# A change to a kernel

A Trainium2 kernel in Tile. Each change is traced through the code before it is run; then its result is given, and at the end why.

## The inputs

From the reference program:

~~~python
kernel_name = 'mk_flamingo_gated_d2_seqx_r4_c6ae40'
~~~

The reference program's inputs, by name, type and shape:

~~~text
x: float32 [16, 128, 512]
ctx_512: float32 [16, 128, 128]
g_xattn: float32 [2]
g_ffn: float32 [2]
L0_xattn_Wq: float32 [2048, 512]
L0_xattn_w_kc_q: float32 [16, 128, 384]
L0_xattn_w_kc_kv: float32 [16, 128, 128]
L0_xattn_W_qr: float32 [16, 384, 64]
L0_xattn_W_kr: float32 [16, 128, 64]
L0_xattn_Wo: float32 [512, 2048]
L0_ffn_Wr: float32 [512, 8]
L0_ffn_br: float32 [8]
L0_ffn_W1: float32 [512, 2048]
L0_ffn_b1: float32 [2048]
L0_ffn_W2: float32 [2048, 512]
L0_ffn_b2: float32 [512]
L0_ffn_A1: float32 [8, 16, 512]
L0_ffn_B1: float32 [8, 2048, 16]
L0_ffn_A2: float32 [8, 16, 2048]
L0_ffn_B2: float32 [8, 512, 16]
L1_xattn_Wq: float32 [512, 512]
L1_xattn_Wkv_expand: float32 [1024, 128]
L1_xattn_Wout: float32 [512, 512]
L1_ffn_U: float32 [8, 512, 64]
L1_ffn_V: float32 [8, 64, 512]
L1_ffn_W1: float32 [512, 512]
L1_ffn_b1: float32 [512]
L1_ffn_W2: float32 [512, 8]
L1_ffn_b2: float32 [8]
~~~

## The kernel

This version passes the check below. Parts that the changes do not touch are left out, as marked.

~~~python
from contextlib import ExitStack
import concourse.bass as bass
import concourse.tile as tile
from concourse import mybir
from concourse.bass import ts
from concourse.masks import make_causal_mask, make_identity
from concourse._compat import with_exitstack
F32 = mybir.dt.float32
AF = mybir.ActivationFunctionType
ALU = mybir.AluOpType
AX = mybir.AxisListType
PSUM = bass.MemoryType.PSUM
P = 128
NB = 16
D = 512
ND = D // P
GB = 4
NG = NB // GB
GT = GB * P
H = 16
NPAIR = H // 2
R = 64
QC = 3
FF = 2048
NF = FF // P
# ... lines 26 to 28 left out
HD = 32
K2 = 8
BK = 32
NK = P // BK
AHEAD = 2
R2 = 64
EPS = 1e-5
MASKED = -3.4028234663852886e38
# ... lines 37 to 46 left out
):
    nc = tc.nc
    const = ctx.enter_context(tc.tile_pool(name="const", bufs=1))
    xp = ctx.enter_context(tc.tile_pool(name="xp", bufs=1))
    wp = ctx.enter_context(tc.tile_pool(name="wp", bufs=1))
    lnp = ctx.enter_context(tc.tile_pool(name="lnp", bufs=2))
    ps_mm = ctx.enter_context(tc.tile_pool(name="ps_mm", bufs=4, space=PSUM))
    ps_tr = ctx.enter_context(tc.tile_pool(name="ps_tr", bufs=2, space=PSUM))
    ps_acc = ctx.enter_context(tc.tile_pool(name="ps_acc", bufs=2, space=PSUM))
    def mm_tile(name):
        return ps_mm.tile([P, 512], F32, tag="mm", name=name)
    def tr_tile(name):
        return ps_tr.tile([P, 512], F32, tag="tr", name=name)
    def acc_tile(name):
        return ps_acc.tile([P, 512], F32, tag="acc", name=name)
    flip = [0]
    def evacuate(dst, src):
        flip[0] ^= 1
        if flip[0]:
            nc.vector.tensor_copy(dst, src)
        else:
            nc.scalar.copy(dst, src)
    ident = const.tile([P, P], F32, name="ident")
    make_identity(nc, ident)
    mv1 = const.tile([P, NB, 2], F32, name="mv1")
    rstd1 = const.tile([P, NB], F32, name="rstd1")
    eps_t = const.tile([P, 1], F32, name="eps_t")
# ... lines 74 to 77 left out
    xt = []
# ... lines 79 to 82 left out
    gate_x = [gates[:, i : i + 1] for i in range(2)]
    gate_f = [gates[:, 2 + i : 3 + i] for i in range(2)]
    cos_sb = const.tile([P, P], F32, name="cos_sb")
    sin_sb = const.tile([P, P], F32, name="sin_sb")
    wkr_sb = wp.tile([P, H * R], F32, tag="w4", name="wkr_sb")
    fq = wp.tile([P, ND, H * R], F32, tag="w16", name="fq")
    fo = wp.tile([P, H, D], F32, tag="w32a", name="fo")
# ... lines 90 to 93 left out
    mw2_sb = const.tile([P, ND, K2], F32, name="mw2_sb")
    mb1_sb = const.tile([P, ND], F32, name="mb1_sb")
    mb2_sb = const.tile([P, K2], F32, name="mb2_sb")
    def layernorm_T(layer, g):
        n = f"{layer}_{g}"
        xnT = lnp.tile([P, ND, GT], F32, tag="xnT", name=f"xnT_{n}", bufs=1)
        mv = lnp.tile([P, GB, 2], F32, tag="mv", name=f"mv_{n}")
        for i in range(GB):
            st = lnp.tile([P, 6], F32, tag="st", name=f"st_{n}_{i}")
# ... lines 103 to 108 left out
            xn = lnp.tile([P, D], F32, tag="xn", name=f"xn_{n}_{i}")
# ... lines 110 to 118 left out
    ordered = [False]
    def matmul(*args, **kw):
        ins = nc.tensor.matmul(*args, **kw)
        if ordered[0]:
            tc.keep_in_program_order(ins)
    def transpose(*args):
        ins = nc.tensor.transpose(*args)
        if ordered[0]:
            tc.keep_in_program_order(ins)
    def send(dst, src):
        ins = nc.sync.dma_start(out=dst, in_=src)
        if ordered[0]:
            tc.keep_in_program_order(ins)
    def residual(b, ps, gate):
        nc.vector.scalar_tensor_tensor(xt[b], ps, gate, xt[b], ALU.mult, ALU.add)
    def exp_normalised(small, src, dst, n):
        nmx = small.tile([P, 4], F32, tag="nmx", name=f"nmx_{n}")
        nc.vector.tensor_reduce(
            nmx, src.rearrange("p (i l) -> p i l", l=P), AX.X, ALU.max, negate=True
        )
        den = small.tile([P, 4], F32, tag="den", name=f"den_{n}")
        for i in range(4):
            nc.scalar.activation(
                dst[:, ts(i, P)], src[:, ts(i, P)], AF.Exp,
                bias=nmx[:, i : i + 1], accum_out=den[:, i : i + 1],
            )
        rden = small.tile([P, 4], F32, tag="rden", name=f"rden_{n}")
        nc.vector.reciprocal(rden, den)
        d3 = dst.rearrange("p (i l) -> p i l", l=P)
        nc.gpsimd.tensor_tensor(
            d3, d3, rden.unsqueeze(2).to_broadcast([P, 4, P]), ALU.mult
        )
    with tc.tile_pool(name="a0", bufs=2) as ap, tc.tile_pool(name="a0s", bufs=3) as sp:
        def load_kv(g):
            kv = ap.tile([P, GB, P], F32, tag="kv", name=f"kv_{g}", bufs=1)
# ... lines 154 to 194 left out
        with tc.tile_pool(name="fold", bufs=3, side="right") as fp:
# ... lines 196 to 254 left out
            kvT_0 = ap.tile([P, GT], F32, tag="kvT", name="kvT_0", bufs=1)
# ... lines 256 to 269 left out
        rp = right_pools.enter_context(tc.tile_pool(name="a0r", bufs=2, side="right"))
# ... lines 271 to 285 left out
        for t, src in (
            (wr_sb, f_wr.rearrange("(c p) e -> p c e", p=P)),
            (br_sb, f_br.partition_broadcast(P)),
            (bias1_sb, f_b1.rearrange("(c p) -> p c", p=P)),
            (bias2_sb, f_b2.partition_broadcast(P)),
            (mw2_sb, m_w2.rearrange("(c p) e -> p c e", p=P)),
# ... lines 292 to 298 left out
                st = lnp.tile([P, 6], F32, tag="st", name=f"st_a0_{g}_{i}")
# ... lines 300 to 304 left out
            xnT = lnp.tile([P, ND, GT], F32, tag="xnT", name=f"xnT_a0_{g}", bufs=1)
# ... lines 306 to 308 left out
            xn = lnp.tile([P, D], F32, tag="xn", name=f"xn_a0_{g}_{i}")
# ... lines 310 to 317 left out
        def latents(g):
            tr = acc_tile(f"kvtr_{g}")
            for i in range(GB):
                transpose(tr[:, ts(i, P)], roped[g][:, i, :], ident)
            kvT = ap.tile([P, GT], F32, tag="kvT", name=f"kvT_{g}", bufs=1)
            evacuate(kvT, tr)
            roped[g] = roped[g], kvT
        roped, normal = {0: (kvr_0, kvT_0)}, {}
        k_r, q_r = {0: k_0}, {0: q_0}
        ebs, eTs, cxs = {}, {}, {}
        def score(b):
            g, i = divmod(b, GB)
            scores = [mm_tile(f"s_ps{b}_{t}") for t in range(4)]
            for p in range(NPAIR):
                for j in range(2):
                    rows = slice(j * R, (j + 1) * R)
                    matmul(
                        scores[p // 4 * 2 + j][:, ts(p % 4, P)],
                        q_r[g][p][rows, ts(i, P)], k_r[g][p][rows, ts(i, P)],
                        start=True, stop=True,
                    )
            eb = rp.tile([P, H, P], F32, tag="eb", name=f"eb_{b}")
            eTs[b] = rp.tile([P, H, P], F32, tag="eT", name=f"eT_{b}")
            for t in range(4):
                e = ap.tile([P, 4 * P], F32, tag="e", name=f"e_{b}_{t}", bufs=3)
                exp_normalised(sp, scores[t], e, f"a0_{b}_{t}")
                nc.vector.transpose(
                    eb[:, 4 * t : 4 * t + 4, :], e.rearrange("p (n l) -> p n l", l=P)
                )
            ebs[b] = eb
        def carry(b):
            for q in range(NK):
                for k in range(NK):
                    send(eTs[b][ts(k, BK), :, ts(q, BK)], ebs[b][ts(q, BK), :, ts(k, BK)])
# ... lines 352 to 364 left out
        def project(b):
            y_ps = acc_tile(f"y_ps{b}")
            for t in range(4):
                for n in range(4):
                    h = 8 * (t // 2) + 2 * n + t % 2
                    matmul(
                        y_ps, cxs[b][t][:, ts(n, P)], fo[:, h, :],
                        start=(t == 0 and n == 0), stop=(t == 3 and n == 3),
                    )
            residual(b, y_ps, gate_x[0])
# ... lines 375 to 378 left out
        def load_quarters(u):
            q = op.tile([P, 4, 2, P], F32, tag="wo", name=f"quarters_{u}")
            if u < NF // 2:
                near, far = ts(u, P), ts(u + NF // 2, P)
                for n, (half, cols) in enumerate(((0, near), (1, near), (1, far), (0, far))):
                    rows = slice(half * 2 * P, (half + 1) * 2 * P)
                    send(q[:, n], f_w1[rows, cols].rearrange("(c p) f -> p c f", p=P))
            else:
                for n in range(2):
                    rows = slice((u - NF // 2 + n * NF // 2) * P, (u - NF // 2 + n * NF // 2 + 1) * P)
# ... lines 389 to 430 left out
        ordered[0] = True
        for s in range(AHEAD):
            score(s)
        for p in range(NPAIR):
            fold_outward(p, *outward[p])
            if p + 4 < NPAIR:
                outward.append(load_outward(p + 4))
            if p == 3:
                carry(0)
        for s in range(NB + AHEAD):
            b = s - AHEAD
# ... lines 442 to 444 left out
            if AHEAD <= s < NB:
                score(s)
            if s == NB + AHEAD - 1:
                right_pools.close()
                wf_pool = tc.tile_pool(name="wf", bufs=1, side="right")
                wf = wf_pool.__enter__()
# ... lines 451 to 464 stand in the diff
                for i in range(2):
                    normalise(g, s % GB * 2 - 4 + i)
            if b >= 0:
                project(b)
            if 0 < s < NB:
                carry(s)
            for _ in range(0 if s < AHEAD else 2 if s % GB < 2 else 1):
                combine_next()
            if g < NG:
                if s % GB == 0:
                    kv_next = load_kv(g)
                elif s % GB == 1:
                    roped[g] = rope(g, kv_next)
                    deviations(g)
                elif s % GB == 3:
                    k_r[g], q_r[g] = [], []
# ... lines 481 to 490 stand in the diff
    nc.vector.tensor_tensor(b2_d, b2_sb[:, : D // 2], b2_sb[:, D // 2 :], ALU.subtract)
    downs = []
    def load_down():
        n = len(downs)
        if n == 7 * NG:
            return
        w = ring2[:, n % 3]
        downs.append(w)
        near, far = f_w2[: FF // 2], f_w2[FF // 2 :]
        src = (
            near[:, lo], w2_kept[1], far[:, lo], w2_kept[2], w2_kept[0], far[:, hi],
            w2_kept[3],
        )[n % 7]
        if n % 7 in (0, 2, 5):
            src = src.rearrange("(c p) d -> p c d", p=P)
        send(w, src)
    for _ in range(3):
# ... lines 508 to 510 left out
    def measure(g):
# ... lines 512 to 514 left out
        for i in range(GB):
            st = lnp.tile([P, 6], F32, tag="st", name=f"st_f0_{g}_{i}")
# ... lines 517 to 520 left out
        nc.vector.reciprocal(q.rstd, q.rstd)
        return q
    def standardise(q, part):
        g = q.g
        if part == 0:
            q.xnT = lnp.tile([P, ND, GT], F32, tag="xnT", name=f"xnT_f0_{g}", bufs=1)
        for i in range(2 * part, 2 * part + 2):
            xn = lnp.tile([P, D], F32, tag="xn", name=f"xn_f0_{g}_{i}")
            nc.vector.tensor_scalar(
                xn, xt[g * GB + i], q.mv[:, i, 0:1], q.rstd[:, i : i + 1],
                ALU.subtract, ALU.mult,
            )
            tr = tr_tile(f"xtr_f0_{g}_{i}")
            for c in range(ND):
                transpose(tr[:, ts(c, P)], xn[:, ts(c, P)], ident)
            evacuate(q.xnT[:, :, ts(i, P)], tr.rearrange("p (c t) -> p c t", t=P))
    def moments1(b):
        st = lnp.tile([P, 6], F32, tag="st", name=f"st_a1_{b}")
        nc.vector.bn_stats(st, xt[b])
        nc.vector.bn_aggr(mv1[:, b, :], st)
# ... lines 541 to 555 stand in the diff
        for i in range(GB):
            for c in range(ND):
                matmul(
                    r_ps[:, ts(i, E)], xnT[:, c, ts(i, P)], wr_sb[:, c, :],
                    start=(c == 0), stop=(c == ND - 1),
                )
        def small(name, w=E):
            shape = [P, GB, w] if w > 1 else [P, GB]
            return sp.tile(shape, F32, tag=name, name=f"{name}_{g}")
        def per_token(v):
            return v.unsqueeze(2).to_broadcast([P, GB, E])
        pr = small("pr")
        nc.vector.tensor_tensor(
            pr, r_ps[:, : GB * E].rearrange("p (i e) -> p i e", e=E),
            br_sb.unsqueeze(1).to_broadcast([P, GB, E]), ALU.add,
        )
        top = small("top", 1)
        nc.vector.tensor_reduce(top, pr, AX.X, ALU.max)
        nc.vector.tensor_tensor(pr, pr, per_token(top), ALU.subtract)
        nc.scalar.activation(pr, pr, AF.Exp)
# ... lines 576 to 580 left out
        for k in range(2):
# ... lines 582 to 588 left out
            first = small(f"first{k}", 1)
# ... lines 590 to 595 left out
        q.ratio, q.first, q.both = small("ratio", 1), small("gw0", 1), small("gws", 1)
# ... lines 597 to 599 left out
        nc.vector.tensor_scalar(q.both, q.both, gate_f[0], None, ALU.mult)
        nc.vector.tensor_scalar(q.first, w_k[0], gate_f[0], None, ALU.mult)
        q.sel = sel_k
    def spread(q):
        g = q.g
        q.selT = []
        for what in range(3):
            wide = tp.tile([P, GB * E, ER], F32, tag="t", name=f"wide_{g}_{what}")
            if what < 2:
                src = q.sel[what].rearrange("p i e -> p (i e)")
                nc.gpsimd.tensor_copy(
                    wide, src.unsqueeze(2).to_broadcast([P, GB * E, ER])
                )
            else:
                nc.gpsimd.tensor_copy(
                    wide.rearrange("p (i e) r -> p i (e r)", e=E),
                    q.ratio.unsqueeze(2).to_broadcast([P, GB, P]),
                )
            wide = wide.rearrange("p (i e) r -> p i (e r)", e=E)
# ... lines 619 to 625 stand in the diff
        t_ps = tr_tile(f"t_ps{g}")
        for c in range(ND):
            matmul(
                t_ps, a1_sb[:, c, :], q.xnT[:, c, :], start=(c == 0), stop=(c == ND - 1)
# ... lines 630 to 636 stand in the diff
            q.t1.append(t)
    def quarter_tokens(q):
        g, xnT = q.g, q.xnT
# ... lines 640 to 646 stand in the diff
        nc.gpsimd.tensor_tensor(t_3, b22, b12, ALU.subtract)
        nc.vector.tensor_tensor(t_4, b21, t_2, ALU.subtract)
        q.rhs = [b11, b21, t_4, t_1, t_2, t_3, b22]
    def up_pair(q, m):
        g = q.g
        w = ups.pop((g, m))
        far = m + NF // 2
        bias, bias_f = bias1_sb[:, m : m + 1], bias1_sb[:, far : far + 1]
        ps = [tr_tile(f"hs_ps{g}_{m}_{n}") for n in range(2)]
        ps += [mm_tile(f"ht_ps{g}_{m}_{n}") for n in range(2)]
        def product(bank, cols, n):
            dst = ps[bank][:, cols]
            for c in range(2):
# ... lines 660 to 666 stand in the diff
        base_f = tp.tile([P, GT], F32, tag="t", name=f"base_{g}_{far}")
        p1, u2, u3, u4 = part("p1"), part("u2"), part("u3"), part("u4")
        nc.scalar.copy(p1, product(0, lo, 0))
        biased_sum(base[:, lo], product(1, lo, 1), bias, p1)
        nc.vector.tensor_tensor(u2, product(2, lo, 4), p1, ALU.add)
        nc.vector.tensor_tensor(u3, product(0, hi, 5), u2, ALU.add)
        p5 = product(1, hi, 3)
        nc.vector.tensor_tensor(u4, p5, u2, ALU.add)
        biased_sum(base_f[:, hi], p5, bias_f, u3)
        biased_sum(base[:, hi], product(2, hi, 6), bias, u4)
# ... lines 677 to 679 left out
        elif g + 1 < NG:
            load_up(g + 1, m + 2 - NF // 2)
        return base, base_f
    def adapt_pair(q, m, bases):
        g = q.g
        if m == 0:
            q.near = fp.tile([P, NF // 2, 2, half], F32, tag="near", name=f"near_{g}")
# ... lines 687 to 689 left out
        for j, base in enumerate(bases):
            f = m + j * NF // 2
            second = tp.tile([P, GT], F32, tag="t", name=f"a_{g}_{f}")
            for k, a in ((1, second), (0, base)):
                l_ps = mm_tile(f"l_ps{g}_{f}_{k}")
                matmul(l_ps, b1_sb[:, ts(f, P)], q.t1[k], start=True, stop=True)
                nc.vector.tensor_tensor(a, l_ps, base, ALU.add)
                nc.scalar.activation(a, a, AF.Gelu_apprx_tanh)
            nc.vector.tensor_tensor(second, second, q.ratioT, ALU.mult)
            mix = (q.near, q.far)[j][:, m].rearrange("p h t -> p (h t)")
            nc.gpsimd.tensor_tensor(mix, base, second, ALU.add)
            acts.append((f, (base, second)))
        a11, a21, a22 = q.near[:, m, 0], q.near[:, m, 1], q.far[:, m, 1]
        nc.gpsimd.tensor_tensor(s3[:, m], a11, a21, ALU.subtract)
        nc.gpsimd.tensor_tensor(a21, a21, a22, ALU.add)
        nc.gpsimd.tensor_tensor(q.s2[:, m], a21, a11, ALU.subtract)
        return acts
    def adapt(q, m, acts):
        if m == 0:
            q.t2_ps = [acc_tile(f"t2_ps{q.g}_{k}") for k in range(2)]
        for f, act in acts:
            for k in range(2):
                matmul(
                    q.t2_ps[k], a2_sb[:, f, :], act[k],
                    start=(f == 0), stop=(f == NF - 1),
# ... lines 715 to 729 stand in the diff
             q.far[:, :, 1])[n]
# ... lines 731 to 737 stand in the diff
                matmul(
                    dst, a[:, c, ts(i, P)], w[:, c, :],
                    start=(c == 0), stop=(c == NF // 2 - 1 and extra is None),
                )
            if extra is not None:
                t = 2 * extra[0] + i
                matmul(dst, q.t2[:, ts(t, P)], extra[1], start=False, stop=True)
        if n == 2:
            a12 = q.far[:, :, 0]
            nc.gpsimd.tensor_tensor(a12, a12, q.s2, ALU.subtract)
        targets = (
            ((0, lo), (0, hi), (1, lo), (1, hi)), ((0, hi), (1, lo), (1, hi)), ((0, lo),),
            ((1, lo), (1, hi)), ((0, hi), (1, hi)), ((0, hi),), ((1, lo),),
        )[n]
        for i in range(2):
            for h, cols in targets:
                t = 2 * h + i
                dst = xt[g * GB + t][:, cols]
                nc.vector.scalar_tensor_tensor(
                    dst, y_ps[:, ts(i, half)], q.first[:, t : t + 1], dst,
                    ALU.mult, ALU.add,
                )
        load_down()
    def bias_out(q):
        for i in range(GB):
            b = q.g * GB + i
# ... lines 764 to 775 stand in the diff
            if g == 0 and m == 0:
                spread(q)
            if held is not None:
                adapt(q, m - 1, held)
            held = adapt_pair(q, m, bases)
# ... lines 781 to 804 stand in the diff
            elif n == 3:
                route(nxt)
                quarter_tokens(nxt)
# ... lines 808 to 1100 stand in the diff
        np.float32(10000.0), np.arange(0, P, 2, dtype=np.float32) / np.float32(P)
    )
    freqs = np.arange(P, dtype=np.float32)[:, None] * inv.astype(np.float32)[None, :]
# ... lines 1104 to 1106 left out
def kernel(**inputs):
# ... lines 1108 to 1112 left out
    arrays = {
        "x": a["x"],
        "kvc": a["ctx_512"],
# ... lines 1116 to 1147 left out
    for name, v in arrays.items():
        v = np.ascontiguousarray(v)
        sent[f"in_{name}"] = v
        aps.append(
            nc.dram_tensor(
# ... lines 1153 to 1155 left out
    aps.append(nc.dram_tensor("out_0", (NB, P, D), F32, kind="ExternalOutput").ap())
# ... lines 1157 to 1160 left out
~~~

## The check

Each version is built for the chip and then run in the instruction-level simulator with its race detector on. The run must end, and the outputs must be finite and agree with the reference within bounds. A version can fail by a data race, a semaphore race, a deadlock, NaN or inf, wrong values, a read of memory that it has not written, or a refusal by the build. The simulator fills memory that was never written with NaN and refuses most reads of bytes that still belong to an earlier tile. Tile gives a tile its slot at its first write; tiles of one tag take their slots in the order in which the code first writes them, while other ready work may be reordered; a deadlock over slots is found when the kernel is built.

## Change 1, to the kernel above

~~~diff
--- before.py
+++ after.py
@@ -451,14 +451,12 @@
                 a1_sb = wf.tile([P, ND, E * ER], F32, name="a1_sb")
                 b1_sb = wf.tile([P, FF], F32, name="b1_sb")
                 a2_sb = wf.tile([P, NF, E * ER], F32, name="a2_sb")
-                b2_sb = wf.tile([P, D], F32, name="b2_sb")
                 send(a1_sb, f_a1T.rearrange("(c p) r -> p c r", p=P))
                 ring1 = wp.tile([P, 2, FF], F32, tag="w16", name="ring1")
                 for m in range(2):
                     load_up(0, m)
                 send(b1_sb, f_b1T)
                 send(a2_sb, f_a2T.rearrange("(c p) r -> p c r", p=P))
-                send(b2_sb, f_b2T)
             if g < NG and s % GB == 2:
                 latents(g)
             if g < NG and s % GB >= 2:
@@ -481,10 +479,16 @@
                     keys_and_queries(g, range(NPAIR))
     half = GT // 2
     lo, hi = slice(0, half), slice(half, GT)
-    pool0 = ExitStack()
-    fp = pool0.enter_context(tc.tile_pool(name="f0", bufs=1))
-    tp = pool0.enter_context(tc.tile_pool(name="f0t", bufs=8))
-    sp = pool0.enter_context(tc.tile_pool(name="f0s", bufs=1))
+    fp_pool = tc.tile_pool(name="f0", bufs=1)
+    fp = fp_pool.__enter__()
+    up_pools = ExitStack()
+    fh = up_pools.enter_context(tc.tile_pool(name="f0h", bufs=1, side="right"))
+    tp = up_pools.enter_context(tc.tile_pool(name="f0t", bufs=8, side="right"))
+    sp = fp
+    b2_sb = fp.tile([P, D], F32, name="b2_sb")
+    send(b2_sb, f_b2T)
+    akv_sb = wp.tile([P, 2 * D], F32, tag="w4", name="akv_sb")
+    send(akv_sb, a_wkvT)
     ring2 = wp.tile([P, 4, NF // 2, D // 2], F32, tag="w32a", name="ring2")
     s3 = ring2[:, 3]
     b2_d = fp.tile([P, D // 2], F32, name="b2_d")
@@ -541,15 +545,6 @@
     def deviations1(bs):
         nc.scalar.activation(rstd1[:, bs], mv1[:, bs, 1], AF.Sqrt, bias=eps_t)
         nc.vector.reciprocal(rstd1[:, bs], rstd1[:, bs])
-    def tokens1(b, dst):
-        xn = lnp.tile([P, D], F32, tag="xn", name=f"xn_a1_{b}")
-        nc.vector.tensor_scalar(
-            xn, xt[b], mv1[:, b, 0:1], rstd1[:, b : b + 1], ALU.subtract, ALU.mult
-        )
-        tr = tr_tile(f"xtr_a1_{b}")
-        for c in range(ND):
-            transpose(tr[:, ts(c, P)], xn[:, ts(c, P)], ident)
-        evacuate(dst[:, :, ts(b % GB, P)], tr.rearrange("p (c t) -> p c t", t=P))
     def route(q):
         g, xnT = q.g, q.xnT
         r_ps = mm_tile(f"r_ps{g}")
@@ -619,7 +614,7 @@
             tr = tr_tile(f"seltr_{g}_{what}")
             for i in range(GB):
                 transpose(tr[:, ts(i, P)], wide[:, i, :], ident)
-            t = fp.tile([P, GT], F32, tag=f"selT{what}", name=f"selT_{g}_{what}")
+            t = fh.tile([P, GT], F32, tag=f"selT{what}", name=f"selT_{g}_{what}")
             evacuate(t, tr)
             q.selT.append(t)
         q.ratioT = q.selT[2]
@@ -630,7 +625,7 @@
             )
         q.t1 = []
         for k in range(2):
-            t = fp.tile([P, GT], F32, tag=f"t1_{k}", name=f"t1_{g}_{k}")
+            t = fh.tile([P, GT], F32, tag=f"t1_{k}", name=f"t1_{g}_{k}")
             nc.vector.scalar_tensor_tensor(
                 t, t_ps, LORA_SCALE, q.selT[k], ALU.mult, ALU.mult
             )
@@ -640,7 +635,7 @@
         b11, b12 = xnT[:, :2, lo], xnT[:, :2, hi]
         b21, b22 = xnT[:, 2:, lo], xnT[:, 2:, hi]
         t_1, t_2, t_3, t_4 = [
-            fp.tile([P, 2, half], F32, tag=f"T{n}", name=f"T{n}_{g}") for n in range(4)
+            fh.tile([P, 2, half], F32, tag=f"T{n}", name=f"T{n}_{g}") for n in range(4)
         ]
         nc.vector.tensor_tensor(t_1, b12, b11, ALU.subtract)
         nc.vector.tensor_tensor(t_2, b22, t_1, ALU.subtract)
@@ -660,7 +655,7 @@
                 matmul(dst, w[:, n, c, :], q.rhs[n][:, c, :], start=c == 0, stop=c == 1)
             return dst
         def part(name):
-            return fp.tile([P, half], F32, tag=name, name=f"{name}_{g}_{m}", bufs=2)
+            return fh.tile([P, half], F32, tag=name, name=f"{name}_{g}_{m}", bufs=2)
         def biased_sum(dst, product, bias, other):
             nc.vector.scalar_tensor_tensor(dst, product, bias, other, ALU.add, ALU.add)
         base = tp.tile([P, GT], F32, tag="t", name=f"base_{g}_{m}")
@@ -715,15 +710,13 @@
                 )
     def second_ranks(q):
         g = q.g
-        t2 = []
-        for k in range(2):
-            t = tp.tile([P, GT], F32, tag="t", name=f"t2_{g}_{k}")
+        q.t2 = fp.tile([P, GT], F32, tag="t2", name=f"t2_{g}_0")
+        second = tp.tile([P, GT], F32, tag="t", name=f"t2_{g}_1")
+        for k, t in enumerate((q.t2, second)):
             nc.vector.scalar_tensor_tensor(
                 t, q.t2_ps[k], LORA_SCALE, q.selT[k], ALU.mult, ALU.mult
             )
-            t2.append(t)
-        nc.vector.tensor_tensor(t2[0], t2[0], t2[1], ALU.add)
-        q.t2 = t2[0]
+        nc.vector.tensor_tensor(q.t2, q.t2, second, ALU.add)
     def down(q, n):
         g = q.g
         a = (q.near[:, :, 0], q.s2, q.far[:, :, 0], s3, q.near[:, :, 1], q.far[:, :, 0],
@@ -731,7 +724,7 @@
         w = downs[7 * g + n]
         extra = {2: (0, b2_sb[:, lo]), 3: (1, b2_sb[:, hi]), 5: (0, b2_sb[:, hi]),
                  6: (1, b2_d)}.get(n)
-        y_ps = mm_tile(f"fy_ps{g}_{n}")
+        y_ps = (acc_tile if n else mm_tile)(f"fy_ps{g}_{n}")
         for i in range(2):
             dst = y_ps[:, ts(i, half)]
             for c in range(NF // 2):
@@ -764,12 +757,240 @@
             nc.vector.scalar_tensor_tensor(
                 xt[b], bias2_sb, q.both[:, i : i + 1], xt[b], ALU.mult, ALU.add
             )
+    scale = 1.0 / float(HD) ** 0.5
+    near = [False]
+    def drain(dst, src):
+        if near[0]:
+            nc.vector.tensor_copy(dst, src)
+        else:
+            evacuate(dst, src)
+    def turned(layer, b, xn, dst):
+        tr = tr_tile(f"xtr_{layer}_{b}")
+        for c in range(ND):
+            transpose(tr[:, ts(c, P)], xn[:, ts(c, P)], ident)
+        drain(dst[:, :, ts(b % GB, P)], tr.rearrange("p (c t) -> p c t", t=P))
+    kv, kvT, xa, ks, qs = {}, {}, {}, {}, {}
+    def load_latents(g):
+        kv[g] = le.tile([P, GB, P], F32, tag="kv", name=f"kv1_{g}", bufs=1)
+        send(kv[g], kvc[g * GB : (g + 1) * GB].rearrange("b l d -> l b d"))
+    def latents(g):
+        tr = tr_tile(f"kv1tr_{g}")
+        for i in range(GB):
+            transpose(tr[:, ts(i, P)], kv[g][:, i, :], ident)
+        kvT[g] = le.tile([P, GT], F32, tag="kvT", name=f"kv1T_{g}")
+        drain(kvT[g], tr)
+        if g + 1 < NG:
+            load_latents(g + 1)
+    def keys(g, c):
+        k_ps = tr_tile(f"k1_ps{g}_{c}")
+        matmul(k_ps, akv_sb[:, ts(c, P)], kvT[g], start=True, stop=True)
+        k_c = le.tile([P, GT], F32, tag=f"k{c}", name=f"k1_{g}_{c}", bufs=1)
+        drain(k_c, k_ps)
+        ks.setdefault(g, []).append(k_c)
+    xn1 = {}
+    def normal1(b):
+        xn1[b] = lnp.tile([P, D], F32, tag="xn", name=f"xn_a1_{b}")
+        nc.vector.tensor_scalar(
+            xn1[b], xt[b], mv1[:, b, 0:1], rstd1[:, b : b + 1], ALU.subtract, ALU.mult
+        )
+    def tokens(b):
+        g = b // GB
+        if b % GB == 0:
+            xa[g] = lnp.tile([P, ND, GT], F32, tag="xnT", name=f"xnT_a1_{g}", bufs=1)
+        turned("a1", b, xn1[b], xa[g])
+    def queries(g, c):
+        q_ps = tr_tile(f"q1_ps{g}_{c}")
+        for d in range(ND):
+            matmul(
+                q_ps, aqo_sb[:, d, ts(c, P)], xa[g][:, d, :],
+                start=(d == 0), stop=(d == ND - 1),
+            )
+        q_c = le.tile([P, GT], F32, tag=f"q{c}", name=f"q1_{g}_{c}")
+        drain(q_c, q_ps)
+        qs.setdefault(g, []).append(q_c)
+    vs, eTs, ebs, oTs = {}, {}, {}, {}
+    def score(b):
+        g, i = divmod(b, GB)
+        v_ps = tr_tile(f"v1_ps{b}")
+        matmul(
+            v_ps, kvT[g][:, ts(i, P)], akv_sb[:, D:], start=True, stop=True
+        )
+        vs[b] = le.tile([P, D], F32, tag="v", name=f"v1_{b}", bufs=AHEAD + 1)
+        nc.scalar.copy(vs[b], v_ps)
+        scores = [mm_tile(f"s1_ps{b}_{j}") for j in range(4)]
+        for jp in range(2):
+            for c in range(ND):
+                for j in (2 * jp, 2 * jp + 1):
+                    rows = slice(j * HD, (j + 1) * HD)
+                    matmul(
+                        scores[j][:, ts(c, P)],
+                        qs[g][c][rows, ts(i, P)], ks[g][c][rows, ts(i, P)],
+                        start=True, stop=True,
+                    )
+        ebs[b] = eb
+        for j in range(4):
+            e = le.tile([P, 4 * P], F32, tag="e", name=f"e1_{b}_{j}", bufs=4)
+            nc.vector.scalar_tensor_tensor(
+                e.rearrange("p (c l) -> p c l", l=P),
+                scores[j].rearrange("p (c l) -> p c l", l=P),
+                scale, causal_b, ALU.mult, ALU.add,
+            )
+            exp_normalised(ls, e, e, f"a1_{b}_{j}")
+            nc.vector.transpose(
+                ebs[b][:, 4 * j : 4 * j + 4, :], e.rearrange("p (c l) -> p c l", l=P)
+            )
+    def carry(b):
+        eTs[b] = late[:, 0] if b % 2 else eT_even
+        for q in range(NK):
+            for k in range(q + 1):
+                send(eTs[b][ts(k, BK), :, ts(q, BK)], ebs[b][ts(q, BK), :, ts(k, BK)])
+    def values(b):
+        o_ps = acc_tile(f"o1_ps{b}")
+        for c in range(ND):
+            for j in range(4):
+                h = 4 * c + j
+                matmul(
+                    o_ps[j * HD : (j + 1) * HD, ts(c, P)],
+                    vs[b][:, ts(h, HD)], eTs[b][:, 4 * j + c, :],
+                    start=True, stop=True,
+                )
+        oTs[b] = ap.tile([P, 4 * P], F32, tag="oT", name=f"o1T_{b}")
+        nc.scalar.copy(oTs[b], o_ps)
+    def project(b):
+        y_ps = acc_tile(f"y1_ps{b}")
+        for c in range(ND):
+            matmul(
+                y_ps, oTs[b][:, ts(c, P)], aqo_sb[:, ND + c, :],
+                start=(c == 0), stop=(c == ND - 1),
+            )
+        residual(b, y_ps, gate_x[1])
+        st = lnp.tile([P, 6], F32, tag="st", name=f"st_f1_{b}")
+        nc.vector.bn_stats(st, xt[b])
+        nc.vector.bn_aggr(mvf[:, b, :], st)
+    xf, hs, al, av, avT = {}, {}, {}, {}, {}
+    def ffn_normal(g):
+        bs = slice(g * GB, (g + 1) * GB)
+        nc.scalar.activation(rstdf[:, bs], mvf[:, bs, 1], AF.Sqrt, bias=eps_t)
+        nc.vector.reciprocal(rstdf[:, bs], rstdf[:, bs])
+        for i in range(GB):
+            b = g * GB + i
+            nc.vector.tensor_scalar(
+                late[:, 1, 4 * i : 4 * i + 4].rearrange("p c t -> p (c t)"), xt[b],
+                mvf[:, b, 0:1], rstdf[:, b : b + 1], ALU.subtract, ALU.mult,
+            )
+    def ffn_tokens(g):
+        xf[g] = late[:, 2 + g % 2].rearrange("p (d i) t -> p d (i t)", d=ND)
+        for i in range(GB):
+            turned("f1", g * GB + i, late[:, 1, 4 * i : 4 * i + 4].rearrange(
+                "p c t -> p (c t)"), xf[g])
+    def hidden(g, c):
+        h_ps = tr_tile(f"h1_ps{g}_{c}")
+        for d in range(ND):
+            matmul(
+                h_ps, mw_sb[:, d, ts(c, P)], xf[g][:, d, :],
+                start=(d == 0), stop=(d == ND - 1),
+            )
+        h_c = ap.tile([P, GT], F32, tag=f"h{c}", name=f"h1_{g}_{c}", bufs=1)
+        if near[0]:
+            nc.vector.tensor_scalar(
+                h_c, h_ps, mb1_sb[:, c : c + 1], 0.0, ALU.add, ALU.max
+            )
+        else:
+            nc.scalar.activation(h_c, h_ps, AF.Relu, bias=mb1_sb[:, c : c + 1])
+        hs.setdefault(g, []).append(h_c)
+    def shares(g):
+        l_ps = acc_tile(f"l1_ps{g}")
+        for i in range(GB):
+            for c in range(ND):
+                matmul(
+                    l_ps[:, ts(i, K2)], hs[g][c][:, ts(i, P)], mw2_sb[:, c, :],
+                    start=(c == 0), stop=(c == ND - 1),
+                )
+        a = al[g] = ls.tile([P, GB, K2], F32, tag="al", name=f"al_{g}")
+        nc.vector.tensor_tensor(
+            a, l_ps[:, : GB * K2].rearrange("p (i k) -> p i k", k=K2),
+            mb2_sb.unsqueeze(1).to_broadcast([P, GB, K2]), ALU.add,
+        )
+        red = ls.tile([P, GB], F32, tag="red", name=f"red_{g}")
+        red_b = red.unsqueeze(2).to_broadcast([P, GB, K2])
+        nc.vector.tensor_reduce(red, a, AX.X, ALU.max)
+        nc.vector.tensor_tensor(a, a, red_b, ALU.subtract)
+        nc.scalar.activation(a, a, AF.Exp)
+        nc.vector.tensor_reduce(red, a, AX.X, ALU.add)
+        nc.vector.reciprocal(red, red)
+        nc.vector.tensor_tensor(a, a, red_b, ALU.mult)
+    def ranks(b):
+        g, i = divmod(b, GB)
+        v_ps = tr_tile(f"vx_ps{b}")
+        for d in range(ND):
+            matmul(
+                v_ps, xf[g][:, d, ts(i, P)], mw_sb[:, ND + d, :],
+                start=(d == 0), stop=(d == ND - 1),
+            )
+        av[b] = ap.tile([P, D], F32, tag="av", name=f"av_{b}")
+        nc.vector.tensor_tensor(
+            av[b].rearrange("p (k r) -> p k r", r=R2),
+            v_ps.rearrange("p (k r) -> p k r", r=R2),
+            al[g][:, i, :].unsqueeze(2).to_broadcast([P, K2, R2]), ALU.mult,
+        )
+    def turn_ranks(b):
+        tr = tr_tile(f"avtr_{b}")
+        for c in range(ND):
+            transpose(tr[:, ts(c, P)], av[b][:, ts(c, P)], ident)
+        avT[b] = ap.tile([P, D], F32, tag="avT", name=f"avT_{b}")
+        drain(avT[b], tr)
+    def mixture(b):
+        y_ps = acc_tile(f"my_ps{b}")
+        for c in range(ND):
+            matmul(
+                y_ps, avT[b][:, ts(c, P)], mw_sb[:, 2 * ND + c, :],
+                start=(c == 0), stop=(c == ND - 1),
+            )
+        residual(b, y_ps, gate_f[1])
+        done.append(b)
+    done = []
+    def store(keep):
+        while len(done) > keep:
+            b = done.pop(0)
+            send(out[b], xt[b])
+    def next_queries(g):
+        for c in range(ND):
+            yield 16, lambda c=c: queries(g, c)
+    def mixtures(g):
+        for c in range(ND):
+            yield 16, lambda c=c: hidden(g, c)
+        yield 5, lambda: shares(g)
+        b = g * GB
+        for n in range(GB + 2):
+            if n < GB:
+                yield 16, lambda n=n: ranks(b + n)
+            if 1 <= n <= GB:
+                yield 3, lambda n=n: turn_ranks(b + n - 1)
+            if 2 <= n:
+                yield 16, lambda n=n: mixture(b + n - 2)
+    def at(step, units):
+        return [(step, n, u) for n, u in units]
+    fill = at(AHEAD, next_queries(1)) + at(4.5, next_queries(2))
+    fill += at(6.5, mixtures(0)) + at(8.5, next_queries(3))
+    fill += at(10.5, mixtures(1)) + at(14.5, mixtures(2))
+    owed = [0]
+    normals = {3: (8, 9), 4: (10, 11), 7: (12, 13), 8: (14, 15)}
+    def take(step, cost):
+        owed[0] += cost
+        while owed[0] > 0:
+            if not fill or fill[0][0] > step:
+                owed[0] = 0
+                break
+            _, n, unit = fill.pop(0)
+            unit()
+            owed[0] -= n
     q = measure(0)
     for part in range(2):
         standardise(q, part)
     route(q)
     quarter_tokens(q)
     for g in range(NG):
+        last = g == NG - 1
         held = None
         for m in range(NF // 2):
             bases = up_pair(q, m)
@@ -781,24 +1002,22 @@
             if g > 0 and m == 3:
                 for b in range((g - 1) * GB, g * GB):
                     moments1(b)
-        last = g == NG - 1
         if last:
             deviations1(slice(0, g * GB))
+            aqo_sb = wp.tile([P, 2 * ND, D], F32, tag="w16", name="aqo_sb")
+            for n, w in enumerate((a_wqT, a_woT)):
+                send(aqo_sb[:, n * ND : (n + 1) * ND, :], w.rearrange("(c p) d -> p c d", p=P))
         else:
             nxt = measure(g + 1)
         down(q, 0)
         adapt(q, NF // 2 - 1, held)
         bias_out(q)
         second_ranks(q)
+        if last:
+            break
         for n in range(1, 7):
             down(q, n)
-            if last:
-                if n == 1:
-                    xa_0 = lnp.tile([P, ND, GT], F32, tag="xnT", name="xnT_a1_0", bufs=1)
-                if n <= 2:
-                    for i in range(2):
-                        tokens1(2 * n - 2 + i, xa_0)
-            elif n == 1:
+            if n == 1:
                 standardise(nxt, 0)
             elif n == 2:
                 standardise(nxt, 1)
@@ -808,293 +1027,94 @@
             elif n == 6:
                 spread(nxt)
         q = nxt
-    ordered[0] = False
-    pool0.close()
-    aqo_sb = wp.tile([P, 2 * ND, D], F32, tag="w16", name="aqo_sb")
-    nc.sync.dma_start(out=aqo_sb[:, :ND, :], in_=a_wqT.rearrange("(c p) d -> p c d", p=P))
-    nc.sync.dma_start(out=aqo_sb[:, ND:, :], in_=a_woT.rearrange("(c p) d -> p c d", p=P))
-    akv_sb = wp.tile([P, 2 * D], F32, tag="w4", name="akv_sb")
-    nc.sync.dma_start(out=akv_sb, in_=a_wkvT)
+    up_pools.close()
     wf_pool.__exit__(None, None, None)
-    wm = ctx.enter_context(tc.tile_pool(name="wm", bufs=1, side="right"))
-    mw_sb = wm.tile([P, 3 * ND, D], F32, name="mw_sb")
-    for i, w in enumerate((m_w1, m_vT, m_uT)):
-        nc.sync.dma_start(
-            out=mw_sb[:, i * ND : (i + 1) * ND, :], in_=w.rearrange("(c p) d -> p c d", p=P)
-        )
-    scratch = wp.tile([P, 2 + AHEAD, H, P], F32, tag="w32a", name="scratch")
-    nc.gpsimd.memset(scratch[:, :AHEAD], 0.0)
-    with tc.tile_pool(name="l1", bufs=2) as ap, tc.tile_pool(name="l1s", bufs=3) as sp:
-        scale = 1.0 / float(HD) ** 0.5
-        causal = sp.tile([P, P], F32, name="causal", bufs=1)
-        make_causal_mask(nc, causal, mask_val=MASKED)
-        causal_b = causal.unsqueeze(1).to_broadcast([P, 4, P])
-        near = [False]
-        def drain(dst, src):
-            if near[0]:
-                nc.vector.tensor_copy(dst, src)
-            else:
-                evacuate(dst, src)
-        mvf = sp.tile([P, NB, 2], F32, tag="mvf", name="mvf", bufs=1)
-        rstdf = sp.tile([P, NB], F32, tag="rstdf", name="rstdf", bufs=1)
-        def normal(b):
-            xn = lnp.tile([P, D], F32, tag="xn", name=f"xn_f1_{b}")
-            nc.vector.tensor_scalar(
-                xn, xt[b], mvf[:, b, 0:1], rstdf[:, b : b + 1], ALU.subtract, ALU.mult
-            )
-            return xn
-        def turned(layer, b, xn, dst):
-            tr = tr_tile(f"xtr_{layer}_{b}")
+    le = ctx.enter_context(tc.tile_pool(name="l1e", bufs=2, side="right"))
+    ls = ctx.enter_context(tc.tile_pool(name="l1s", bufs=3, side="right"))
+    causal = ls.tile([P, P], F32, name="causal", bufs=1)
+    make_causal_mask(nc, causal, mask_val=MASKED)
+    causal_b = causal.unsqueeze(1).to_broadcast([P, 4, P])
+    mvf = ls.tile([P, NB, 2], F32, tag="mvf", name="mvf", bufs=1)
+    rstdf = ls.tile([P, NB], F32, tag="rstdf", name="rstdf", bufs=1)
+    eb = le.tile([P, H, P], F32, name="eb1", bufs=1)
+    eT_even = le.tile([P, H, P], F32, name="eT1", bufs=1)
+    nc.gpsimd.memset(eT_even, 0.0)
+    load_latents(0)
+    for n in range(1, 3):
+        for b in (2 * n - 2, 2 * n - 1):
+            normal1(b)
+        down(q, n)
+        for b in (2 * n - 2, 2 * n - 1):
+            tokens(b)
+    for c in range(ND):
+        queries(0, c)
+    latents(0)
+    for c in range(ND):
+        keys(0, c)
+    score(0)
+    for n in range(3, 5):
+        for b in (2 * n - 2, 2 * n - 1):
+            normal1(b)
+        down(q, n)
+        for b in (2 * n - 2, 2 * n - 1):
+            tokens(b)
+    carry(0)
+    score(1)
+    for n in range(5, 7):
+        down(q, n)
+    fp_pool.__exit__(None, None, None)
+    ap = ctx.enter_context(tc.tile_pool(name="l1", bufs=2))
+    mw_sb = ap.tile([P, 3 * ND, D], F32, name="mw_sb", bufs=1)
+    late = wp.tile([P, 4, H, P], F32, tag="w32a", name="late")
+    nc.gpsimd.memset(late[:, 0], 0.0)
+    carry(1)
+    for n, w in enumerate((m_w1, m_vT, m_uT)):
+        send(mw_sb[:, n * ND : (n + 1) * ND, :], w.rearrange("(c p) d -> p c d", p=P))
+    for s in range(AHEAD, NB + AHEAD):
+        b = s - AHEAD
+        first, second, third = (0, 18, 14) if s < GB + AHEAD else (14, 28, 20)
+        values(b)
+        turn = s < NB and s % GB == 0
+        if turn:
+            latents(s // GB)
+        take(s, first)
+        if turn:
             for c in range(ND):
-                transpose(tr[:, ts(c, P)], xn[:, ts(c, P)], ident)
-            drain(dst[:, :, ts(b % GB, P)], tr.rearrange("p (c t) -> p c t", t=P))
-        kv, kvT, xa, ks, qs = {}, {}, {}, {}, {}
-        def load_latents(g):
-            kv[g] = ap.tile([P, GB, P], F32, tag="kv", name=f"kv1_{g}", bufs=1)
-            send(kv[g], kvc[g * GB : (g + 1) * GB].rearrange("b l d -> l b d"))
-        def latents(g):
-            tr = tr_tile(f"kv1tr_{g}")
-            for i in range(GB):
-                transpose(tr[:, ts(i, P)], kv[g][:, i, :], ident)
-            kvT[g] = ap.tile([P, GT], F32, tag="kvT", name=f"kv1T_{g}")
-            drain(kvT[g], tr)
-            if g + 1 < NG:
-                load_latents(g + 1)
-        def keys(g, c):
-            k_ps = tr_tile(f"k1_ps{g}_{c}")
-            matmul(k_ps, akv_sb[:, ts(c, P)], kvT[g], start=True, stop=True)
-            k_c = ap.tile([P, GT], F32, tag=f"k{c}", name=f"k1_{g}_{c}", bufs=1)
-            drain(k_c, k_ps)
-            ks.setdefault(g, []).append(k_c)
-        def tokens(g, i):
-            if i == 0:
-                xa[g] = lnp.tile([P, ND, GT], F32, tag="xnT", name=f"xnT_a1_{g}", bufs=1)
-            tokens1(g * GB + i, xa[g])
-        def queries(g, c):
-            q_ps = tr_tile(f"q1_ps{g}_{c}")
-            for d in range(ND):
-                matmul(
-                    q_ps, aqo_sb[:, d, ts(c, P)], xa[g][:, d, :],
-                    start=(d == 0), stop=(d == ND - 1),
-                )
-            q_c = ap.tile([P, GT], F32, tag=f"q{c}", name=f"q1_{g}_{c}")
-            drain(q_c, q_ps)
-            qs.setdefault(g, []).append(q_c)
-        vs, eTs, ebs, oTs = {}, {}, {}, {}
-        def score(b):
-            g, i = divmod(b, GB)
-            v_ps = tr_tile(f"v1_ps{b}")
-            matmul(
-                v_ps, kvT[g][:, ts(i, P)], akv_sb[:, D:], start=True, stop=True
-            )
-            vs[b] = ap.tile([P, D], F32, tag="v", name=f"v1_{b}", bufs=AHEAD + 1)
-            nc.scalar.copy(vs[b], v_ps)
-            scores = [mm_tile(f"s1_ps{b}_{j}") for j in range(4)]
-            for jp in range(2):
-                for c in range(ND):
-                    for j in (2 * jp, 2 * jp + 1):
-                        rows = slice(j * HD, (j + 1) * HD)
-                        matmul(
-                            scores[j][:, ts(c, P)],
-                            qs[g][c][rows, ts(i, P)], ks[g][c][rows, ts(i, P)],
-                            start=True, stop=True,
-                        )
-            eTs[b] = scratch[:, b % AHEAD]
-            ebs[b] = scratch[:, AHEAD + b % 2]
-            for j in range(4):
-                e = ap.tile([P, 4 * P], F32, tag="e", name=f"e1_{b}_{j}", bufs=4)
-                nc.vector.scalar_tensor_tensor(
-                    e.rearrange("p (c l) -> p c l", l=P),
-                    scores[j].rearrange("p (c l) -> p c l", l=P),
-                    scale, causal_b, ALU.mult, ALU.add,
-                )
-                exp_normalised(sp, e, e, f"a1_{b}_{j}")
-                nc.vector.transpose(
-                    ebs[b][:, 4 * j : 4 * j + 4, :], e.rearrange("p (c l) -> p c l", l=P)
-                )
-        def carry(b):
-            for q in range(NK):
-                for k in range(q + 1):
-                    send(eTs[b][ts(k, BK), :, ts(q, BK)], ebs[b][ts(q, BK), :, ts(k, BK)])
-        def values(b):
-            o_ps = acc_tile(f"o1_ps{b}")
-            for c in range(ND):
-                for j in range(4):
-                    h = 4 * c + j
-                    matmul(
-                        o_ps[j * HD : (j + 1) * HD, ts(c, P)],
-                        vs[b][:, ts(h, HD)], eTs[b][:, 4 * j + c, :],
-                        start=True, stop=True,
-                    )
-            oTs[b] = ap.tile([P, 4 * P], F32, tag="oT", name=f"o1T_{b}")
-            nc.scalar.copy(oTs[b], o_ps)
-        def project(b):
-            y_ps = acc_tile(f"y1_ps{b}")
-            for c in range(ND):
-                matmul(
-                    y_ps, oTs[b][:, ts(c, P)], aqo_sb[:, ND + c, :],
-                    start=(c == 0), stop=(c == ND - 1),
-                )
-            residual(b, y_ps, gate_x[1])
-            st = lnp.tile([P, 6], F32, tag="st", name=f"st_f1_{b}")
-            nc.vector.bn_stats(st, xt[b])
-            nc.vector.bn_aggr(mvf[:, b, :], st)
-        xf, hs, al, av, avT = {}, {}, {}, {}, {}
-        def ffn_tokens(g):
-            xf[g] = ap.tile([P, ND, GT], F32, tag="xf", name=f"xnT_f1_{g}")
-            bs = slice(g * GB, (g + 1) * GB)
-            nc.scalar.activation(rstdf[:, bs], mvf[:, bs, 1], AF.Sqrt, bias=eps_t)
-            nc.vector.reciprocal(rstdf[:, bs], rstdf[:, bs])
-            for b in range(g * GB, (g + 1) * GB):
-                turned("f1", b, normal(b), xf[g])
-        def hidden(g, c):
-            h_ps = tr_tile(f"h1_ps{g}_{c}")
-            for d in range(ND):
-                matmul(
-                    h_ps, mw_sb[:, d, ts(c, P)], xf[g][:, d, :],
-                    start=(d == 0), stop=(d == ND - 1),
-                )
-            h_c = ap.tile([P, GT], F32, tag=f"h{c}", name=f"h1_{g}_{c}", bufs=1)
-            if near[0]:
-                nc.vector.tensor_scalar(
-                    h_c, h_ps, mb1_sb[:, c : c + 1], 0.0, ALU.add, ALU.max
-                )
-            else:
-                nc.scalar.activation(h_c, h_ps, AF.Relu, bias=mb1_sb[:, c : c + 1])
-            hs.setdefault(g, []).append(h_c)
-        def shares(g):
-            l_ps = acc_tile(f"l1_ps{g}")
-            for i in range(GB):
-                for c in range(ND):
-                    matmul(
-                        l_ps[:, ts(i, K2)], hs[g][c][:, ts(i, P)], mw2_sb[:, c, :],
-                        start=(c == 0), stop=(c == ND - 1),
-                    )
-            a = al[g] = sp.tile([P, GB, K2], F32, tag="al", name=f"al_{g}")
-            nc.vector.tensor_tensor(
-                a, l_ps[:, : GB * K2].rearrange("p (i k) -> p i k", k=K2),
-                mb2_sb.unsqueeze(1).to_broadcast([P, GB, K2]), ALU.add,
-            )
-            red = sp.tile([P, GB], F32, tag="red", name=f"red_{g}")
-            red_b = red.unsqueeze(2).to_broadcast([P, GB, K2])
-            nc.vector.tensor_reduce(red, a, AX.X, ALU.max)
-            nc.vector.tensor_tensor(a, a, red_b, ALU.subtract)
-            nc.scalar.activation(a, a, AF.Exp)
-            nc.vector.tensor_reduce(red, a, AX.X, ALU.add)
-            nc.vector.reciprocal(red, red)
-            nc.vector.tensor_tensor(a, a, red_b, ALU.mult)
-        def ranks(b):
-            g, i = divmod(b, GB)
-            v_ps = tr_tile(f"vx_ps{b}")
-            for d in range(ND):
-                matmul(
-                    v_ps, xf[g][:, d, ts(i, P)], mw_sb[:, ND + d, :],
-                    start=(d == 0), stop=(d == ND - 1),
-                )
-            av[b] = ap.tile([P, D], F32, tag="av", name=f"av_{b}")
-            nc.vector.tensor_tensor(
-                av[b].rearrange("p (k r) -> p k r", r=R2),
-                v_ps.rearrange("p (k r) -> p k r", r=R2),
-                al[g][:, i, :].unsqueeze(2).to_broadcast([P, K2, R2]), ALU.mult,
-            )
-        def turn_ranks(b):
-            tr = tr_tile(f"avtr_{b}")
-            for c in range(ND):
-                transpose(tr[:, ts(c, P)], av[b][:, ts(c, P)], ident)
-            avT[b] = ap.tile([P, D], F32, tag="avT", name=f"avT_{b}")
-            drain(avT[b], tr)
-        def mixture(b):
-            y_ps = acc_tile(f"my_ps{b}")
-            for c in range(ND):
-                matmul(
-                    y_ps, avT[b][:, ts(c, P)], mw_sb[:, 2 * ND + c, :],
-                    start=(c == 0), stop=(c == ND - 1),
-                )
-            residual(b, y_ps, gate_f[1])
-            done.append(b)
-        done = []
-        def store(keep):
-            while len(done) > keep:
-                b = done.pop(0)
-                send(out[b], xt[b])
-        def next_queries(g):
-            for i in range(GB):
-                yield 3, lambda i=i: tokens(g, i)
-            for c in range(ND):
-                yield 16, lambda c=c: queries(g, c)
-        def mixtures(g):
-            for c in range(ND):
-                yield 16, lambda c=c: hidden(g, c)
-            yield 5, lambda: shares(g)
-            b = g * GB
-            for n in range(GB + 2):
-                if n < GB:
-                    yield 16, lambda n=n: ranks(b + n)
-                if 1 <= n <= GB:
-                    yield 3, lambda n=n: turn_ranks(b + n - 1)
-                if 2 <= n:
-                    yield 16, lambda n=n: mixture(b + n - 2)
-        def at(step, units):
-            return [(step, n, u) for n, u in units]
-        fill = at(0, next_queries(1)) + at(3.5, next_queries(2))
-        fill += at(6.5, mixtures(0)) + at(8, next_queries(3))
-        fill += at(10.5, mixtures(1)) + at(14.5, mixtures(2))
-        owed = [0]
-        def take(step, cost):
-            owed[0] += cost
-            while owed[0] > 0:
-                if not fill or fill[0][0] > step:
-                    owed[0] = 0
-                    break
-                _, n, unit = fill.pop(0)
-                unit()
-                owed[0] -= n
-        ordered[0] = True
-        load_latents(0)
-        xa[0] = xa_0
-        for c in range(ND):
-            queries(0, c)
-        latents(0)
-        for c in range(ND):
-            keys(0, c)
-        for b in range(NB - GB, NB):
-            moments1(b)
-        deviations1(slice(NB - GB, NB))
-        for s in range(NB + AHEAD):
-            b = s - AHEAD
-            first, second, third = (0, 18, 14) if s < GB + AHEAD else (14, 28, 20)
-            if b >= 0:
-                values(b)
-            turn = 0 < s < NB and s % GB == 0
-            if turn:
-                latents(s // GB)
-            take(s, first)
-            if turn:
-                for c in range(ND):
-                    keys(s // GB, c)
-                owed[0] -= 17
-            if b > 0 and b % GB == 0:
-                ffn_tokens(b // GB - 1)
-                owed[0] -= 12
-            if s < NB:
-                score(s)
-                near[0] = True
-            take(s + 0.5, second)
-            near[0] = False
-            if b >= 0:
-                project(b)
-            take(s + 0.5, third)
-            if s < NB:
-                carry(s)
-            store(2)
-        owed[0] = 0
-        take(NB, 2 * 16)
-        ffn_tokens(NG - 1)
-        take(NB, 1000)
-        for _, unit in mixtures(NG - 1):
-            unit()
-            store(1)
-        store(0)
+                keys(s // GB, c)
+            owed[0] -= 17
+        if s in normals:
+            for b1 in normals[s]:
+                tokens(b1)
+            owed[0] -= 6
+        if b > 0 and b % GB == 0:
+            ffn_tokens(b // GB - 1)
+            owed[0] -= 12
+        if s < NB:
+            score(s)
+            near[0] = True
+        take(s + 0.5, second)
+        near[0] = False
+        project(b)
+        take(s + 0.5, third)
+        if s == AHEAD:
+            for b1 in range(NB - GB, NB):
+                moments1(b1)
+            deviations1(slice(NB - GB, NB))
+        for b1 in normals.get(s + 1, ()):
+            normal1(b1)
+        if b % GB == GB - 1:
+            ffn_normal(b // GB)
+        if s < NB:
+            carry(s)
+        store(2)
+    owed[0] = 0
+    take(NB, 2 * 16)
+    ffn_tokens(NG - 1)
+    take(NB, 1000)
+    for _, unit in mixtures(NG - 1):
+        unit()
+        store(1)
+    store(0)
 def _rope_tables():
     import numpy as np
     inv = np.float32(1.0) / np.power(
~~~

### Trace

1. Hunks in order.
 - wf loses `b2_sb` and its send.
 - `f0` becomes a manually opened left pool `fp`. `f0h` and `f0t` become right pools, `sp = fp`, `b2_sb` goes to `fp`, and `akv_sb` (tag w4) is loaded early.
 - `tokens1` goes.
 - `selT`, `t1`, `T0..T3` and the `part` tiles move to `fh`.
 - `second_ranks` keeps `q.t2` in `fp`.
 - `down` takes an acc bank for n > 0, and an mm bank for n = 0.
 - The layer-1 helpers move up. `eb` is one buffer, `eT` is split between `eT_even` and `late[:, 0]`, `xf` lies in `late[:, 2..3]`, and normalising splits into `normal1` and `tokens`.
 - The group loop breaks in its last group after `second_ranks`.
 - The tail interleaves `down(q, 1..6)` with layer-1 tokens, queries and scores. Then the loop runs s = 2..17 with `fill` and `normals`.

2. Pool nesting. On the right, `wf` opens first, then `f0h` and `f0t`. `up_pools.close()` comes before `wf_pool.__exit__`, so the order is last in, first out. On the left, `fp` closes before `l1` opens. After `up_pools.close()`, `down(q, 1..6)` reads `q.near`, `q.far`, `q.s2`, `q.t2`, `q.first`, `b2_sb` and `b2_d`. The printed ones come from `fp`: `near`, `t2`, `b2_sb`, `b2_d`, and `first` through `sp = fp`. The `far` and `s2` lines are left out. No `fh` or `tp` tile is visibly read after the close, since `second` and `selT` end in `second_ranks`. The full space total cannot be formed, because several tiles are left out.

3. The w-tags. `akv_sb` is 2·512·4 = 4096 bytes, and `wkr_sb` is 16·64·4 = 4096 bytes, so the size fits the slot. `aqo_sb` replaces `ring1` after the last `up_pair` in program order; for g = 3 no `load_up(g + 1, ...)` runs. `late` replaces `ring2` after `down(q, 6)`. All of these wait only on earlier work.

4. The acc banks. `t2_ps` holds both acc banks until `second_ranks`. Does `down(q, 0)` wait on them? It uses `(acc_tile if n else mm_tile)`, which for n = 0 is an mm bank. `down(q, 1)` follows `second_ranks`, which reads both banks. No cycle.

5. The eT and eb buffers. `eT_even` is zeroed before `carry(0)`, and `late[:, 0]` before `carry(1)`. `carry` sends only k ≤ q, and the rest stays 0. eT for block 2 reuses `eT_even`: `values(0)` stands at the top of s = 2, and `carry(2)` at its end. `eb` is rewritten by `score(1)` only after the `carry(0)` sends in the code, and by `score(2)` after those of `carry(1)`; Tile orders those overlaps. The writes reach every byte that is read.

6. Order of normalised blocks against residuals. `normals = {3: (8, 9), 4: (10, 11), 7: (12, 13), 8: (14, 15)}`. `normal1(8)` runs at the end of s = 2, while `project(8)` comes at s = 10. `moments1(12..15)` and `deviations1` run at s = 2, and `normal1(12)` at the end of s = 6. Statistics precede use. The `xn` tag has two slots, and each pair is consumed before the next pair is made.

7. The `xnT` tag has `bufs=1` in `lnp`. `xa[0]` is written by `tokens(0..3)` and read by `queries(0, 0..3)`, which all stand before `tokens(4)`. `xa[1]` is written by `tokens(4..7)` in the n = 3, 4 loop. Its readers are `next_queries(1)`, the head of `fill` at step 2. `xa[2]` takes the same slot at `tokens(8)`, at s = 3. Question: have all four `queries(1, c)` been issued before then?

8. Budget by hand, with `owed` = 0 at the start.
 - s = 2: `first, second, third` = 0, 18, 14, because 2 < 6. `take(2, 0)` issues nothing. `take(2.5, 18)`: owed 18, `queries(1, 0)` leaves 2, and `queries(1, 1)` leaves −14. `take(2.5, 14)`: owed 0, and `while owed[0] > 0` does not run.
 - s = 3: `values(1)`, no turn, and `take(3, 0)` issues nothing.
 - Then `if s in normals:` holds, and `tokens(8)` and `tokens(9)` are issued. At this point `queries(1, 2)` and `queries(1, 3)` are still in `fill`.
 - `owed[0] -= 6` gives −6 and `score(3)` follows. `take(3.5, 18)` reaches 12 and issues `queries(1, 2)`, leaving −4. `take(3.5, 14)` reaches 10 and issues `queries(1, 3)`.
 So the last two readers of `xa[1]` come after the first write of `xa[2]` and after `score(3)` in program order.

9. Can reordering rescue this? `tokens(8)` calls `turned`: four transposes into `tr_tile`, then `drain(dst[:, :, ts(0, P)], ...)`, which is the first write of `xa[2]`. That write needs the one `xnT` slot, which is released only after `queries(1, 2)` and `queries(1, 3)` have read `xa[1]`. Both are TensorE matmuls passed to `tc.keep_in_program_order`, since `ordered[0]` is True from the first phase on and the line that set it to False is removed. The transposes of blocks 8 and 9 take the two `tr` banks (`ps_tr`, `bufs=2`). `score(3)` then begins with `v_ps = tr_tile(...)`, a third tile of that tag, which needs the bank of block 8 or of block 9. Each is freed only when the drain of its block has read it. Both drains write `xa[2]`, so they wait for `queries(1, 2)` and `queries(1, 3)`, and these stand behind the `v_ps` matmul in the kept order. The `q_ps` of `queries(1, 2)` is itself a `tr` tile written later still. The cycle closes: drain of 8 or 9 → `xnT` slot → `queries(1, 2..3)` → `v1_ps3` → `tr` bank → drain of 8 or 9.

10. Is the cycle special to this trip? For `xa[3]` at s = 7:
 - s = 4 begins at −6; keys subtract 17 and tokens 6, giving −29; 18 and 14 bring 3, so `queries(2, 0)` runs and leaves −13.
 - s = 5: 18 gives 5, so `queries(2, 1)` runs and leaves −11; 14 gives 3, so `queries(2, 2)` runs and leaves −13.
 - s = 6: `first` = 14 gives 1, so `queries(2, 3)` runs.
 All four precede `tokens(12)` at s = 7. Only the trip at s = 3 is short, where s = 2 grants 32 units against the 64 needed.

11. Remaining places. `xf` alternates between `late[:, 2]` and `late[:, 3]`. `late[:, 1]` is filled by `ffn_normal` at the end of an iteration and read by `ffn_tokens` in the next. `mw_sb` is sent after `carry(1)` and before `hidden`. No other fault shows.

12. Weighing. The slot cycle at s = 3 follows from fixed Python arithmetic, one `xnT` slot, two `tr` banks and a kept TensorE order, so it holds on every schedule. Nothing printed fails earlier. The forecast is a slot deadlock, found when the kernel is built, between `tokens(8)`, `score(3)` and `queries(1, 2)`.

Verdict before the run: it deadlocks (chance of passing: 5 in 100).

### Result

The version deadlocked.

~~~text
DeadlockException: Deadlock detected!
Tile xnT_a1_2_7048 (needed by I-7054, InstTensorCopy from kernel.py::68) is waiting for a slot of tag 'xnT' of pool 'lnp' (bufs=1); all of that tag's slots are held by xnT_a1_1_6685.
Tile v1_ps3_7061 (needed by I-7062, InstMatmult from kernel.py::121) is waiting for a slot of tag 'tr' of pool 'ps_tr' (bufs=2); all of that tag's slots are held by xtr_a1_8_7049, xtr_a1_9_7055.
Tile xn_a1_12_7615 (needed by I-7616, InstTensorScalarPtr from kernel.py::793) is waiting for a slot of tag 'xn' of pool 'lnp' (bufs=2); all of that tag's slots are held by xn_a1_10_7160, xn_a1_11_7162.
If the tiles on a line above must be live at the same time, raise bufs= for their tag or give some of them another tag.
  line 1177, in kernel: with tile.TileContext(nc) as tc:
~~~

## Trying a fix

Steps 7 to 9 found this. The message matches: `xnT_a1_2` waits for the single `xnT` slot held by `xnT_a1_1`; `v1_ps3` waits for both `tr` banks, held by `xtr_a1_8` and `xtr_a1_9`. A repair must issue all four `queries(1, c)` before `tokens(8)`.

~~~diff
--- before.py
+++ after.py
@@ -1073,5 +1073,5 @@
     for s in range(AHEAD, NB + AHEAD):
         b = s - AHEAD
-        first, second, third = (0, 18, 14) if s < GB + AHEAD else (14, 28, 20)
+        first, second, third = (32 if s == AHEAD else 0, 18, 14) if s < GB + AHEAD else (14, 28, 20)
         values(b)
         turn = s < NB and s % GB == 0
~~~

At s = 2, 32 units issue `queries(1, 0)` and `queries(1, 1)`, and 18 more issue the other two, all before `tokens(8)`. Later, `queries(2, 3)` comes at s = 6, before `tokens(12)`, and `queries(3, 3)` by the end of s = 11, before `score(12)`. The patch adds no buffer. The main risk is a second fault in left-out lines or a race in the reused `late` tile, which the deadlock hid; this seems less likely than a pass. Chance of passing: 82 in 100.

The patched version passed the check.

The pass confirms that issuing all four `queries(1, c)` in s = 2 removes the deadlock, and no second fault showed; the patched version was not run on a chip. It cures the fault for the check and keeps the change. It gives up part of the spreading: two queries now precede `score(2)`, and none is left for s = 3. The words "must issue all four" above the patch are too strict: a second `xnT` slot would also break the cycle, if space allows.

## Why change 1 failed

With one slot in a tag, every reader of the old tile has to stand before the first write of the next one wherever a kept engine order, or the order of first writes in another tag, would put it behind work that waits for that write. Here that work is the first write of `v1_ps3`, which waits for a `tr` bank. `tc.keep_in_program_order` puts `queries(1, 2)` behind it, and so does the tag `tr`, since the `q_ps` of that query is a later tile of the tag. Before the change `next_queries` yielded `tokens` in the same list, behind the earlier queries, so the budget could delay them but not reorder them.

On a chip. The build stops while the instructions are being ordered, so no program exists and nothing reaches a chip.

The trace in hindsight. Right cause: steps 8 and 9 decided it. One false number: step 10, "32 units against the 64 needed". `while owed[0] > 0` issues the fourth unit once the grants exceed 3·16 = 48, so 49 would do; 32 is still short. The patched version grants 64 at s = 2. The recounts of steps 8 and 10 hold for the failing version: −14, 0, −6, 12, −4, 10, and −29, 3, −13. Step 2 leaves `far`, `s2` and the space total open; the patched version's pass on the check settles them.

To carry over. When a change takes the writes of a one-slot tile out of a cost-budgeted work list and pins them to fixed loop steps, run the budget by hand and check that every reader of the old tile is issued before the pinned write, wherever a kept engine order or the order of first writes in a shared tag would hold a later reader back.
